# A change to a kernel

A Trainium2 kernel in raw Bass. Each change is traced through the code before it is run; then its result is given, and at the end why.

## The inputs

From the reference program:

~~~python
kernel_name = 'mk_prb_d1_jaxref_r4_38b7f1'
~~~

The reference program's inputs, by name, type and shape:

~~~text
L0_attn_x: float32 [2, 2048, 256]
L0_attn_time_decay: float32 [256]
L0_attn_time_first: float32 [256]
L0_attn_key_w: float32 [256, 256]
L0_attn_value_w: float32 [256, 256]
L0_attn_recep_w: float32 [256, 256]
L0_attn_out_w: float32 [256, 256]
L0_ffn_gate_w: float32 [8, 256]
L0_ffn_gate_b: float32 [8]
L0_ffn_w1: float32 [8, 256, 256]
L0_ffn_b1: float32 [8, 256]
L0_ffn_w3: float32 [8, 256, 256]
L0_ffn_b3: float32 [8, 256]
L0_ffn_w2: float32 [8, 256, 256]
L0_ffn_b2: float32 [8, 256]
L0_ffn_ws1: float32 [512, 256]
L0_ffn_bs1: float32 [512]
L0_ffn_ws3: float32 [512, 256]
L0_ffn_bs3: float32 [512]
L0_ffn_ws2: float32 [256, 512]
L0_ffn_bs2: float32 [256]
~~~

## The kernel

This version passes the check below. Parts that the changes do not touch are left out, as marked.

~~~python
from contextlib import ExitStack
import concourse.bass as bass
from concourse import mybir
F32 = mybir.dt.float32
F32R = mybir.dt.float32r
BF16 = mybir.dt.bfloat16
I32 = mybir.dt.int32
ALU = mybir.AluOpType
ACT = mybir.ActivationFunctionType
AX_X = mybir.AxisListType.X
ds = bass.ds
P = 128
B, T, C = 2, 2048, 256
TOK = B * T
E, TOPK = 8, 2
FF, SF = 256, 512
KC = C // P
KS = SF // P
TIMES = 256
STEP = B * TIMES
NSTEP = T // TIMES
Q = STEP // P
NT = TOK // P
HALF = TIMES // P
WALL = 2 * FF + C
# ... lines 26 to 31 stand in the diff
BATCH = 8
class At:
# ... lines 34 to 41 left out
    def uses(self, bufs):
        assert self.n % bufs == 0
        return self.u * (self.n // bufs) + self.r // bufs
    def buf(self, bufs):
        return self.r % bufs
def at_least(eng, sem, value):
    if isinstance(value, int) and value <= 0:
        return
    eng.wait_ge(sem, value)
class Own:
    def __init__(self, eng, sem):
        self.eng, self.sem, self.n = eng, sem, 0
    def mark(self, ins):
        ins.then_inc(self.sem, 1)
        self.n += 1
    def wait(self):
        self.eng.wait_ge(self.sem, self.n)
    def link(self, ins):
        self.mark(ins)
        self.wait()
class OwnIn:
    def __init__(self, eng, sem, at, per, done=0):
        self.eng, self.sem, self.base, self.per, self.n = eng, sem, at.i * per + done, per, 0
    def mark(self, ins):
        ins.then_inc(self.sem, 1)
        self.n += 1
    def wait(self):
        self.eng.wait_ge(self.sem, self.base + self.n)
    def link(self, ins):
        self.mark(ins)
# ... lines 72 to 78 stand in the diff
    nw_d = nc.dram_tensor("first_rows", (2 * E, 2 * FF), F32, kind="Internal").ap()
    y_d = nc.dram_tensor("expert_rows", (TILES * P, C), F32, kind="Internal").ap()
    with ExitStack() as kept:
        def sb(name, shape, dt, stack=kept, side=None):
            return stack.enter_context(nc.sbuf_tensor(name, shape, dt, side=side))
        ident = sb("ident", [P, P], F32)
        slots = sb("slots", [P, TOPK, NT], I32)
        gates = sb("gates", [P, TOPK, NT], F32)
        tile_tok = sb("tile_tok", [P, TILES], I32)
        tile_exp = sb("tile_exp", [P, TILES], I32)
        vec_tf = sb("vec_tf", [P, KC], F32)
        vec_td = sb("vec_td", [P, KC], F32)
        y_stored = [kept.enter_context(nc.semaphore(f"y_stored{b}")) for b in range(2)]
        coef_stored = kept.enter_context(nc.semaphore("coef_stored"))
        with ExitStack() as experts:
            y = [sb(f"y{b}", [P, 2, C], F32, experts, "right") for b in range(2)]
# ... lines 95 to 107 stand in the diff
            vr_hi, vr_lo = (sb(f"vr_{s}", [P, KC, 2 * C], F32R) for s in ("hi", "lo"))
            col_hi0 = sb("col_hi0", [P, KC, STEP], F32R)
# ... lines 110 to 130 stand in the diff
                route_sync(sp)
                experts_sync(sp)
# ... lines 133 to 148 left out
            @block.vector
            def _(dve):
# ... lines 151 to 158 stand in the diff
        def bank(name, shape):
            return ctx.enter_context(nc.psum_tensor(name, shape, F32))
        def sem(name):
            return kept.enter_context(nc.semaphore(name))
        NX, NN = 4, 4
# ... lines 164 to 172 left out
        std = [sb(f"std{b}", [P, Q], F32) for b in range(2)]
        rstd = [sb(f"rstd{b}", [P, Q], F32) for b in range(2)]
        early = sb("early", [P, 1], F32)
        gw = sb("gw", [P, KC, E], F32)
# ... lines 177 to 188 stand in the diff
        lane = sb("lane", [P, P], F32)
        desc_i = sb("desc_i", [P, E], I32)
        desc = sb("desc", [P, E], F32)
        logits = sb("logits", [P, NT, E], F32)
        score = maps[0][:].rearrange("p (j e) -> p j e", e=E)
# ... lines 194 to 198 left out
        mask = sb("mask", [P, E, NT], BF16)
# ... lines 200 to 211 left out
        after = [t[:].rearrange("p q c -> p (q c)").bitcast(BF16) for t in xin]
# ... lines 213 to 230 left out
        s_small = sem("s_small")
# ... lines 232 to 243 left out
        s_wlo = sem("s_wlo")
# ... lines 245 to 252 left out
        s_Lg = sem("s_Lg")
        s_LT = sem("s_LT")
# ... lines 255 to 265 stand in the diff
        s_mask = sem("s_mask")
        s_cnt = sem("s_cnt")
# ... lines 268 to 272 left out
        s_tok = sem("s_tok")
# ... lines 274 to 277 left out
        HIGH, LOW, LESS = 6, 2, 12
# ... lines 279 to 294 left out
        def split_lo(dve, i):
            dve.wait_ge(s_whi, i + 1)
            hi, lo = (w[:, i, :] for w in w_parts)
            nc.vector.tensor_tensor(lo, lo.bitcast(F32), hi.bitcast(F32), ALU.subtract).then_inc(s_wlo, 1)
        def sync(sp):
# ... lines 300 to 305 left out
            def load_w(i):
                sp.dma_start(w_parts[1][:, i, :].bitcast(F32), wv[ds(i, 1)].rearrange("o p n -> p (o n)")
                             ).then_inc(s_w[i], 16)
            load_x(At(0, 0, NSTEP))
            sp.dma_start(gw[:], gate_w).then_inc(s_small, 16)
# ... lines 311 to 317 stand in the diff
                    sp.wait_ge(s_negz, 1)
                    sp.dma_start(w_neg[0:E, :], w_first).then_inc(s_negl, 16)
            def step(a):
# ... lines 321 to 323 left out
                for b in range(B):
                    sp.dma_start(xnv[ds(a.i, 1), :, b, :, :].rearrange("o p h c -> p (o h) c"),
                                 xn[a.buf(NN)][:, b * HALF:(b + 1) * HALF, 1:C + 1]
                                 ).then_inc(s_xout[a.buf(NN)], 16)
                if a.i + SOON >= NSTEP:
                    load_w(a.i + SOON - NSTEP)
            for i in range(NSTEP):
# ... lines 331 to 343 stand in the diff
            own.n += 1
            nc.gpsimd.memset(w_neg[:], 0.0).then_inc(s_negz, 1)
            own.mark(nc.gpsimd.memset(ident[:], 0.0))
            own.wait()
            nc.gpsimd.affine_select(out=ident[:], in_=ident[:], compare_op=ALU.not_equal, fill=1.0,
                                    base=0, pattern=[[-1, P]], channel_multiplier=1).then_inc(s_const, 1)
            nc.gpsimd.affine_select(out=before_f[:], in_=ones_f[:], compare_op=ALU.is_gt, fill=0.0,
                                    base=0, pattern=[[1, P]], channel_multiplier=-1).then_inc(s_const, 1)
            nc.gpsimd.iota(lane_i[:], pattern=[[1, P]], base=0, channel_multiplier=0).then_inc(s_const, 1)
            nc.gpsimd.iota(base_i[:].rearrange("p (i b h) -> p i b h", b=B, h=HALF),
                           pattern=[[TIMES, NSTEP], [T, B], [P, HALF]], base=0,
                           channel_multiplier=0).then_inc(s_const, 1)
            nc.gpsimd.iota(row_i[:], pattern=[[0, 1]], base=0, channel_multiplier=1).then_inc(s_const, 1)
# ... lines 357 to 366 stand in the diff
            pool.dma_start(nw_d, w_neg[:]).then_inc(s_negd, 16)
            pool.wait_ge(s_negd, 16)
            pool.wait_ge(s_row1, 1)
# ... lines 370 to 375 stand in the diff
                nc.scalar.activation(std[a.buf(2)][:], var[a.buf(2)][:], ACT.Sqrt).then_inc(s_std, 1)
# ... lines 377 to 381 left out
            def step(a, more=True):
# ... lines 383 to 387 left out
                nc.scalar.activation(xT[a.i][:, 0, :], ps_T[a.buf(2)][0][:], ACT.Copy)
                nc.scalar.activation(xT[a.i][:, 1, :], ps_T[a.buf(2)][1][:], ACT.Copy).then_inc(s_xT, 1)
                if a.i > 0:
                    logit(a.plus(-1))
# ... lines 392 to 398 stand in the diff
            def exps(n, first_step, last_step):
                t = slice(first_step * Q, last_step * Q)
                act.wait_ge(s_shift, n + 1)
                nc.scalar.activation(score[:, t], work[:, t], ACT.Exp).then_inc(s_exp, 1)
# ... lines 403 to 416 left out
        def tensor(pe):
            def turn(a):
# ... lines 419 to 424 left out
                mm.then_inc(s_T, 1)
            def gate(a):
                pe.wait_ge(s_xT, a.i + 1)
                at_least(pe, s_Lg, a.i - 1)
                for k in range(KC):
                    mm = nc.tensor.matmul(ps_G[a.buf(2)][:], gw[:, k, :], xT[a.i][:, k, :],
                                          start=(k == 0), stop=(k == KC - 1))
                mm.then_inc(s_L, 1)
            def back(a):
                pe.wait_ge(s_Lg, a.i + 1)
                at_least(pe, s_Lc, a.i - 1)
                for q in range(Q):
                    mm = nc.tensor.transpose(ps_L[a.buf(2)][:, q, :], gated[a.buf(2)][:, q * P:(q + 1) * P],
# ... lines 438 to 444 stand in the diff
                if 0 < i <= NSTEP:
# ... lines 446 to 448 left out
            pe.wait_ge(s_mask, 3)
# ... lines 450 to 453 left out
            for n in range(PAIRS // BATCH):
# ... lines 455 to 462 left out
                mm.then_inc(s_hotmm, 1)
        def vector(dve):
            dve.wait_ge(s_const, 6)
            nc.vector.tensor_copy(lane[:], lane_i[:]).then_inc(s_lane, 1)
# ... lines 467 to 471 left out
            nc.vector.tensor_scalar(off127[:], row[:], float(P - 1), float(E), ALU.is_ge, ALU.mult
                                    ).then_inc(s_off, 1)
            dve.wait_ge(s_off, 1)
            nc.vector.tensor_scalar(row_of1[:], lane[:, 0:E], off127[:], None, ALU.add).then_inc(s_row1, 1)
# ... lines 476 to 483 stand in the diff
            nc.vector.memset(keep[:, :, 0:1], 0.0)
            PER = 2
            def measure(a):
                own = OwnIn(dve, s_stat, a, PER)
                dve.wait_ge(s_xin[a.buf(NX)], (a.uses(NX) + 1) * 32)
                for q in range(Q):
                    ins = nc.vector.bn_stats(stats[a.buf(2)][:, q, :], xin[a.buf(NX)][:, q, :])
                own.link(ins)
                dve.sem_inc(s_go, 1)
                for q in range(Q):
                    ins = nc.vector.bn_aggr(mv[a.buf(2)][:, q, :], stats[a.buf(2)][:, q, :])
# ... lines 495 to 499 left out
            def norm(a):
# ... lines 501 to 506 left out
                for q in range(Q):
                    ins = nc.vector.tensor_scalar(xn[a.buf(NN)][:, q, 0:C], xin[a.buf(NX)][:, q, :],
                                                  mv[a.buf(2)][:, q, 0:1], rstd[a.buf(2)][:, q:q + 1],
                                                  ALU.subtract, ALU.mult)
                ins.then_inc(s_xn, 1)
# ... lines 512 to 521 stand in the diff
            for i in range(NSTEP):
# ... lines 523 to 594 left out
            for n in range(PAIRS // BATCH):
# ... lines 596 to 614 left out
                nc.vector.tensor_tensor(hot_in[n % 2][:], part_b[:, 1, sl][:, None, :].broadcast_to([P, P, BATCH]),
                                        lane_b[:], ALU.is_equal).then_inc(s_hot, 1)
                dve.wait_ge(s_hott, n + 1)
                tj = n * BATCH % NT
                nc.vector.tensor_tensor(hot_tok[n % 2][:, 1], hot_tile[n % 2][:],
                                        base_b[:, tj:tj + BATCH][:, None, :].broadcast_to([P, TILES, BATCH]),
                                        ALU.mult).then_inc(s_hotd, 1)
            dve.wait_ge(s_hotmm, PAIRS // BATCH)
            own.link(nc.vector.tensor_copy(tok_f[:], ps_tok[:, 0, :]))
# ... lines 624 to 633 stand in the diff
        def bank(name, shape):
# ... lines 635 to 643 stand in the diff
        x_lo = [sb(f"x_lo{b}", [P, 2, KC, P], F32R) for b in range(2)]
        act1 = sb("act1", [P, 2, FF], F32)
        hid = sb("hid", [P, 2, FF], F32)
        h_hi = [sb(f"h_hi{b}", [P, 2, KC, P], F32R) for b in range(2)]
        h_lo = [sb(f"h_lo{b}", [P, 2, KC, P], F32R) for b in range(2)]
        s_p = sb("s_p", [P, KC, PIECE + 1], F32)
        s_b = sb("s_b", [P, KC, PIECE + 1], F32)
# ... lines 651 to 655 left out
        decay = sb("decay_t", [P, KC, PIECE], F32)
# ... lines 657 to 662 left out
        ps_y = [bank(f"ps_y{b}", [P, 2, C]) for b in range(2)]
# ... lines 664 to 673 left out
        c_hlo = sem("c_hlo")
# ... lines 675 to 680 stand in the diff
        c_wlo = sem("c_wlo")
# ... lines 682 to 685 left out
        t_carry = sem("t_carry")
# ... lines 687 to 697 left out
        def sync(sp):
# ... lines 699 to 711 left out
            sp.wait_ge(s_tok, 1)
# ... lines 713 to 715 left out
            for a in range(DUOS + 1):
# ... lines 717 to 723 left out
                if a == 1:
# ... lines 725 to 730 stand in the diff
                if a == 4 * LAST_V + 4:
                    assert (LAST_V - 1) % 2 == 0
                    sp.wait_ge(coef_stored, LAST_V * 16)
                    sp.dma_start(col0[:].rearrange("p k n -> p (k n)"), columns).then_inc(c_col, 16)
            sp.wait_ge(t_est, NPIECE * 16)
            sp.wait_ge(c_ld, len(loads) * 16)
        def gpsimd(pool):
# ... lines 738 to 746 left out
            def denominator(v):
# ... lines 748 to 755 left out
                nc.gpsimd.tensor_scalar(den[:], den[:], 1e-6, 2.0, ALU.add, ALU.mult).then_inc(t_den, 1)
            def factors(v):
                f = firsts[v % 2]
# ... lines 759 to 764 stand in the diff
                nc.gpsimd.tensor_tensor(lo[:], raw[:], hi[:].bitcast(F32), ALU.subtract).then_inc(c_wlo, 1)
            pool.wait_ge(s_tok, 1)
            for stored in s_xout:
                pool.wait_ge(stored, NSTEP // len(s_xout) * 32)
# ... lines 769 to 777 left out
            less_first(pool, LESS + 3)
            gather(4)
            gather(5)
            for a in range(DUOS):
# ... lines 782 to 787 stand in the diff
                    factors(v - 1)
                if r == 3 and v < NPIECE:
                    denominator(v)
            cut(1, col)
        def tensor(pe):
            def experts(a):
# ... lines 794 to 804 left out
            def three(out, hi, lo, e, cols, last):
                for k in range(KC):
                    for n, (x, w) in enumerate([(hi, w_hi), (hi, w_lo), (lo, w_hi)]):
                        mm = nc.tensor.matmul(out, x[:, k, :],
                                              w[:, ds(e, 1), k, cols].rearrange("p o n -> p (o n)"),
                                              start=(k == 0 and n == 0), stop=(last and k == KC - 1 and n == 2))
                return mm
            def up(a, es):
                if a < E // 2:
                    pe.wait_ge(s_wlo, 2 * KC * (a + 1))
                pe.wait_ge(c_xlo, a + 1)
                at_least(pe, c_h, a - 1)
                for t in range(tiles(a)):
                    mm = three(ps_g[a % 2][:, t, :], x_hi[a % 2][:, t], x_lo[a % 2][:, t], es[t],
                               slice(0, 2 * FF), True)
                mm.then_inc(c_g, 1)
            def turn_h(a):
                pe.wait_ge(c_h, a + 1)
                at_least(pe, c_hlo, a)
                for t in range(tiles(a)):
                    for k in range(KC):
                        mm = nc.tensor.transpose(ps_h[:, t, k, :], hid[:, t, k * P:(k + 1) * P], ident[:])
# ... lines 827 to 843 stand in the diff
            up(0, es[0])
            turn_x(2)
            es[1] = experts(1)
            up(1, es[1])
# ... lines 848 to 858 left out
        def scalar(act):
# ... lines 860 to 884 left out
            def halves(v):
# ... lines 886 to 892 left out
                nc.scalar.activation(decay[:], dif[:, 1], ACT.Relu).then_inc(t_sides, 1)
            def exps(v):
                f = firsts[v % 2]
                act.wait_ge(t_sides, v + 1)
                nc.scalar.activation(decay[:], decay[:], ACT.Exp, scale=-1.0).then_inc(t_exp, 1)
                if v == 0:
                    act.wait_ge(t_feed, 2)
                for c in range(KC):
                    nc.scalar.activation(f[:, 0, c, :], f[:, 0, c, :], ACT.Exp, scale=-1.0, bias=feed[:, c:c + 1])
                nc.scalar.activation(f[:, 1], f[:, 1], ACT.Exp, scale=-1.0).then_inc(t_exp_f, 1)
# ... lines 903 to 908 stand in the diff
            split_hi(act, HIGH + 3)
            cut_x(1)
            split_hi(act, HIGH + 4)
# ... lines 912 to 914 left out
            for a in range(DUOS):
# ... lines 916 to 926 left out
                if a > 0:
# ... lines 928 to 933 stand in the diff
                if a == DUOS - 2:
                    act.wait_ge(c_col, 16)
                    nc.scalar.activation(col[1][:], col0[:], ACT.Copy).then_inc(c_whi, 1)
            result(DUOS - 1)
        def vector(dve):
            def cut_x(a):
# ... lines 940 to 944 left out
                nc.vector.tensor_tensor(x_lo[a % 2][:, 0:n], ps_x[:, 0:n], x_hi[a % 2][:, 0:n].bitcast(F32),
                                        ALU.subtract).then_inc(c_xlo, 1)
# ... lines 947 to 981 left out
            def scan_b(v):
# ... lines 983 to 987 left out
                for c in range(KC):
                    ins = nc.vector.tensor_tensor_scan(out=s_b[:, c, 1:PIECE + 1], data0=decay[:, c, :],
                                                       data1=one[:].broadcast_to([P, PIECE]), initial=s_b[:, c, 0:1],
                                                       op0=ALU.mult, op1=ALU.add)
                ins.then_inc(t_bb, 1)
            def invert(v, i):
                c, h = divmod(i, 2)
                part = den[:, c, h * (PIECE // 2):(h + 1) * (PIECE // 2)]
                dve.wait_ge(t_den, v + 1)
# ... lines 997 to 1002 stand in the diff
            nc.vector.memset(s_b[:, :, 0:1], 0.0).then_inc(t_carry, 1)
            nc.vector.memset(s_p[:, :, 0:1], -10000.0)
            nc.vector.tensor_scalar(grow[:], vec_td[:], 0.0, None, ALU.max).then_inc(t_own, 1)
            dve.wait_ge(t_own, 1)
            nc.vector.tensor_scalar(feed[:], vec_td[:], -10000.0, None, ALU.add).then_inc(t_feed, 1)
            dve.wait_ge(t_feed, 1)
            nc.vector.tensor_scalar(feed[:], feed[:], 10000.0, 0.0, ALU.add, ALU.min).then_inc(t_feed, 1)
# ... lines 1010 to 1023 left out
            for a in range(DUOS):
# ... lines 1025 to 1043 left out
                if r == 2:
                    if v < NPIECE:
                        scan_b(v)
                    if 0 < v < NPIECE:
# ... lines 1048 to 1056 stand in the diff
        def bank(name, shape):
            return ctx.enter_context(nc.psum_tensor(name, shape, F32))
        def sem(name):
            return kept.enter_context(nc.semaphore(name))
# ... lines 1061 to 1064 left out
        xT = [col0, sb("col1", [P, KC, STEP], F32)]
        x_hi = [col_hi0, sb("col_hi1", [P, KC, STEP], F32R)]
        x_lo = [col_lo0, sb("col_lo1", [P, KC, STEP], F32R)]
        res = [sb(f"res{b}", [P, Q, C], F32) for b in range(2)]
# ... lines 1069 to 1074 stand in the diff
        th = sb("th", [P, KC, B, TIMES], F32)
        rw = sb("rw", [P, KC, B, TIMES], F32)
# ... lines 1077 to 1084 left out
        ps_w = [bank(f"ps_w{b}", [P, STEP]) for b in range(4)]
        b_xT = [sem(f"b_xT{b}") for b in range(2)]
        b_res = [sem(f"b_res{b}") for b in range(2)]
# ... lines 1088 to 1091 left out
        b_go = sem("b_go")
        b_whi = sem("b_whi")
# ... lines 1094 to 1100 stand in the diff
        b_rw = sem("b_rw")
        b_ahi = sem("b_ahi")
# ... lines 1103 to 1108 left out
        b_slo = sem("b_slo")
        b_o = sem("b_o")
# ... lines 1111 to 1117 stand in the diff
        LAST = At(NSTEP // 2 - 1, 1, 2)
        def steps(eng, body):
# ... lines 1120 to 1126 left out
        def sync(sp):
            def load_cols(a):
                at_least(sp, b_xhi, a.i - 2)
                at_least(sp, b_xlo, a.i - 2)
                sp.dma_start(xT[a.buf(2)][:].rearrange("p k n -> p (k n)"),
                             xT_d[:, ds(a.i, 1), :].rearrange("p o n -> p (o n)")).then_inc(b_xT[a.buf(2)], 16)
# ... lines 1133 to 1166 left out
        def gpsimd(pool):
            def gather(a):
                at_least(pool, b_slot, a.i * TOPK - TOPK)
                nc.gpsimd.tensor_copy(picked[a.buf(2)][:], slots[:, :, ds(a.i * Q, Q)]).then_inc(b_idx, 1)
                pool.wait_ge(b_idx, a.i + 1)
                pool.sem_inc(b_go, 1)
                for k in range(TOPK):
                    for q in range(Q):
                        pool.indirect_dma_start(
                            out=yg[a.buf(2)][:, k, q, :], out_offset=None, in_=y_d[:, :],
                            in_offset=bass.IndirectOffsetOnAxis(ap=picked[a.buf(2)][:, k, q:q + 1], axis=0)
                        ).then_inc(b_gath[a.buf(2)], 16)
            def cut(a):
                pool.wait_ge(b_xhi, a.i)
# ... lines 1181 to 1198 stand in the diff
                nc.tensor.matmul(out, w_hi, x_hi, start=start, stop=False)
                nc.tensor.matmul(out, w_hi, x_lo, start=False, stop=False)
                return nc.tensor.matmul(out, w_lo, x_hi, start=False, stop=stop)
            def columns(out, hi, lo, n0, xh, xl):
                for k in range(KC):
                    mm = three(out, hi[:, k, n0:n0 + P], lo[:, k, n0:n0 + P], xh[:, k, :], xl[:, k, :],
                               k == 0, k == KC - 1)
                return mm
            def values(a):
                at_least(pe, b_xlo, a.i)
                at_least(pe, b_a, a.i * MIX - MIX + 2)
                for m in range(KC):
                    mm = columns(ps_v[:, m, :], vr_hi, vr_lo, m * P, x_hi[a.buf(2)], x_lo[a.buf(2)])
                mm.then_inc(b_v, 1)
                at_least(pe, b_tanh, a.i)
                for m in range(KC):
                    mm = columns(ps_r[:, m, :], vr_hi, vr_lo, C + m * P, x_hi[a.buf(2)], x_lo[a.buf(2)])
                mm.then_inc(b_r, 1)
            def shared(a):
                for m in range(KS):
# ... lines 1219 to 1222 left out
                    columns(ps_w[m % 2 * 2][:], s13_hi, s13_lo, m * P, x_hi[a.buf(2)], x_lo[a.buf(2)])
                    columns(ps_w[m % 2 * 2 + 1][:], s13_hi, s13_lo, SF + m * P, x_hi[a.buf(2)],
# ... lines 1225 to 1236 stand in the diff
                    pe.wait_ge(b_h, a.i * KS + KS - 1)
                    for q in range(early):
# ... lines 1239 to 1244 left out
                for q in range(Q):
                    if q < early:
                        mm = hidden(q, KS - 1)
                    else:
                        mixed(q)
                        for m in range(KS):
                            mm = hidden(q, m)
                    mm.then_inc(b_o, 1)
# ... lines 1253 to 1256 left out
            def step(a, first, left):
                values(a)
                if first:
                    pe.wait_ge(e_yc, DUOS)
                    pe.wait_ge(b_wlo, 1)
                else:
                    outputs(a.plus(-1))
                shared(a)
# ... lines 1265 to 1270 stand in the diff
            def cut_x(a):
                act.wait_ge(b_xT[a.buf(2)], (a.uses(2) + a.buf(2)) * 16)
                at_least(act, b_z, a.i * KS - KS)
                nc.scalar.activation(x_hi[a.buf(2)][:], xT[a.buf(2)][:], ACT.Copy).then_inc(b_xhi, 1)
# ... lines 1275 to 1315 left out
        def vector(dve):
# ... lines 1317 to 1343 left out
            def receive(a):
                dve.wait_ge(b_tanh, a.i + 1)
                at_least(dve, b_ahi, a.i)
                nc.vector.scalar_tensor_tensor(
                    out=rw[:].rearrange("p k b t -> p (k b t)"), in0=th[:].rearrange("p k b t -> p (k b t)"),
                    scalar=1.0, in1=part_a[:].rearrange("p k b t -> p (k b t)"), op0=ALU.add, op1=ALU.mult
                ).then_inc(b_rw, 1)
# ... lines 1351 to 1357 stand in the diff
                for q in (g % 2 * 2, g % 2 * 2 + 1):
                    ins = nc.vector.scalar_tensor_tensor(
                        out=res[buf][:, q, :], in0=yg[buf][:, k, q, :],
                        scalar=gates[:, k, ds(a.i * Q + q, 1)], in1=res[buf][:, q, :],
                        op0=ALU.mult, op1=ALU.add)
                if g % 2:
                    ins.then_inc(b_slot, 1)
            def add_outputs(a, q0=0, q1=Q):
                dve.wait_ge(b_slot, a.i * TOPK + TOPK)
                for q in range(q0, q1):
                    dve.wait_ge(b_o, a.i * Q + q + 1)
# ... lines 1369 to 1424 left out
def kernel(**inputs):
# ... lines 1426 to 1428 left out
    def get(name):
        return np.asarray(inputs[name])
# ... lines 1431 to 1436 left out
    bias = np.concatenate([get("L0_ffn_b1"), get("L0_ffn_b3")], axis=1)
    arrays = {
# ... lines 1439 to 1441 left out
        "wvr": np.concatenate([cols("L0_attn_value_w"), cols("L0_attn_recep_w")], axis=1),
        "wo": cols("L0_attn_out_w"),
        "gate_w": by_partition(cols("L0_ffn_gate_w")),
# ... lines 1445 to 1456 stand in the diff
    args = [nc.dram_tensor(k, v.shape, mybir.dt.from_np(v.dtype), kind="ExternalInput").ap()
# ... lines 1458 to 1462 left out
~~~

## The check

Each version is built for the chip and then run in the instruction-level simulator with its race detector on. The run must end, and the outputs must be finite and agree with the reference within bounds. A version can fail by a data race, a semaphore race, a deadlock, NaN or inf, wrong values, a read of memory that it has not written, or a refusal by the build. The simulator fills memory that was never written with NaN and refuses most reads of bytes that still belong to an earlier tile.

## Change 1, to the kernel above

~~~diff
--- before.py
+++ after.py
@@ -26,6 +26,7 @@
 TILES = TOK * TOPK // P + E - 1
 DUOS = -(-TILES // 2)
 EPS = 1e-5
+TERMS = 32
 PIECE = 256
 NPIECE = T // PIECE
 PAIRS = TOPK * NT
@@ -72,7 +73,7 @@
         self.wait()
     def close(self):
         assert self.n == self.per, (self.n, self.per)
-def build(nc, x, decay, first, wvr, wo, gate_w, gate_b, w_all, w_first, b_all, ws13, bs1, bs3, ws2, bs2, out):
+def build(nc, x, decay, first, wvr, wo, gate_w, gate_b, w_all, w_first, b_all, ws13, bs1, bs3, ws2, out):
     xn_d = nc.dram_tensor("xn_rows", (TOK, C), F32, kind="Internal").ap()
     xT_d = nc.dram_tensor("xn_columns", (P, NSTEP, KC * STEP), F32, kind="Internal").ap()
     tab_d = nc.dram_tensor("mix_tables", (T // PIECE, P, 3, KC, PIECE), F32, kind="Internal").ap()
@@ -95,13 +96,12 @@
             firsts1 = sb("firsts1", [P, 2, KC, PIECE], F32, experts, "right")
             w_hi = sb("w_hi", [P, E, KC, WALL], F32R, experts, "right")
             w_lo = sb("w_lo", [P, E, KC, WALL], F32R, experts, "right")
-            bias_hl = sb("bias_hl", [P, E, C], F32R, experts, "right")
-            ones2 = sb("ones2", [P, P], F32R, experts, "right")
+            terms = sb("terms", [P, NT, TERMS], F32, experts, "right")
             lane_i = sb("lane_i", [P, P], I32, experts, "right")
             row_of1 = sb("row_of1", [P, E], I32, experts, "right")
             route_sync, route_gpsimd, route_tensor, route_scalar, route_vector, placed = route(
-                nc, kept, x, first, decay, vec_tf, vec_td, gate_w, gate_b, w_all, w_first, nw_d, b_all, xn_d, xT_d, ident, slots, gates,
-                  tile_tok, tile_exp, w_hi, w_lo, bias_hl, ones2, lane_i, row_of1)
+                nc, kept, x, first, decay, vec_tf, vec_td, gate_w, gate_b, w_all, w_first, nw_d, xn_d, xT_d, ident, slots, gates,
+                  tile_tok, tile_exp, w_hi, w_lo, terms, lane_i, row_of1)
             raw_s13 = sb("raw_s13", [P, KC, 2 * SF], F32)
             raw_s2 = sb("raw_s2", [P, KS, C], F32)
             raw_o = sb("raw_o", [P, KC, C], F32)
@@ -110,21 +110,23 @@
             col_lo0 = sb("col_lo0", [P, KC, STEP], F32R)
             vec_b1 = sb("vec_b1", [P, KS], F32)
             vec_b3 = sb("vec_b3", [P, KS], F32)
-            row_b2 = sb("row_b2", [P, 4 * C], F32)
+            rows = sb("rows", [P, Q, C], F32)
+            gT = sb("gT", [P, NSTEP, P], F32R)
+            rows_b = sb("rows_b", [P, Q, C], F32R)
             col0 = sb("col0", [P, KC, STEP], F32)
             raw_vr = sb("raw_vr", [P, KC, 2 * C], F32, experts, "right")
+            rows_hi = sb("rows_hi", [P, Q, C], F32R, experts, "right")
             experts_sync, experts_gpsimd, experts_tensor, experts_scalar, experts_vector, over = run_experts(
                 nc, kept, placed, xn_d, y_d, y, y_stored, firsts1, coef_stored, tab_d, vec_tf, vec_td, ident, tile_tok, tile_exp, w_hi, w_lo,
-                        bias_hl, ones2, (raw_vr, vr_hi, vr_lo), (col0, col_hi0, col_lo0),
+                        terms, (rows, rows_hi, gT, rows_b), (raw_vr, vr_hi, vr_lo), (col0, col_hi0, col_lo0),
                         [(vec_b1[:], bs1), (vec_b3[:], bs3),
                          (raw_s13[:], ws13.rearrange("(k p) n -> p k n", p=P)),
                          (raw_o[:], wo.rearrange("(k p) n -> p k n", p=P)),
-                         (raw_s2[:], ws2.rearrange("(k p) n -> p k n", p=P)),
-                         (row_b2[:, 0:C], bs2.rearrange("(a n) -> a n", a=1).broadcast_to([P, C]))],
+                         (raw_s2[:], ws2.rearrange("(k p) n -> p k n", p=P))], b_all,
                         wvr.rearrange("(k p) n -> p k n", p=P), xT_d[:, 0, :])
         mix_sync, mix_gpsimd, mix_tensor, mix_scalar, mix_vector = mix(
             nc, kept, over, x, xT_d, y_d, y_stored, coef_stored, tab_d, out, slots, gates, vr_hi, vr_lo, raw_s13, raw_o, raw_s2,
-            col0, col_hi0, col_lo0, vec_b1, vec_b3, row_b2)
+            col0, col_hi0, col_lo0, vec_b1, vec_b3, gT, rows_b)
         with nc.Block() as block:
             @block.sync
             def _(sp):
@@ -151,8 +153,8 @@
                 route_vector(dve)
                 experts_vector(dve)
                 mix_vector(dve)
-def route(nc, kept, x, first, decay, vec_tf, vec_td, gate_w, gate_b, w_all, w_first, nw_d, b_all, xn_d, xT_d, ident, slots, gates,
-          tile_tok, tile_exp, w_hi, w_lo, bias_hl, ones2, lane_i, row_of1):
+def route(nc, kept, x, first, decay, vec_tf, vec_td, gate_w, gate_b, w_all, w_first, nw_d, xn_d, xT_d, ident, slots, gates,
+          tile_tok, tile_exp, w_hi, w_lo, terms, lane_i, row_of1):
     with ExitStack() as ctx:
         def sb(name, shape, dt):
             return ctx.enter_context(nc.sbuf_tensor(name, shape, dt))
@@ -177,12 +179,9 @@
         gb = sb("gb", [E, 1], F32)
         w_neg = sb("w_neg", [2 * E, 2 * FF], F32)
         off127 = sb("off127", [P, 1], F32)
-        BR = E * C // P
-        b_raw = sb("b_raw", [P, BR], F32)
-        b_hi = sb("b_hi", [P, BR], F32R)
-        b_lo = sb("b_lo", [P, BR], F32R)
         ones_f = sb("ones_f", [P, P], F32)
-        pick2 = sb("pick2", [P, P], F32)
+        dense = sb("dense", [P, NT, E], F32)
+        dense_hi = sb("dense_hi", [P, NT, E], F32R)
         before_f = sb("before_f", [P, P], F32)
         ones = sb("ones", [P, P], BF16)
         before = sb("before", [P, P], BF16)
@@ -255,11 +254,7 @@
         s_Lc = sem("s_Lc")
         s_xout = [sem(f"s_xout{b}") for b in range(NN)]
         s_Tout = sem("s_Tout")
-        s_bzero = sem("s_bzero")
-        s_bhi = sem("s_bhi")
-        s_blo = sem("s_blo")
-        s_bias = sem("s_bias")
-        s_two = sem("s_two")
+        s_terms = sem("s_terms")
         s_dve = sem("s_dve")
         s_shift = sem("s_shift")
         s_exp = sem("s_exp")
@@ -311,7 +306,6 @@
             sp.dma_start(gb[:], gate_b.rearrange("(n a) -> n a", a=1)).then_inc(s_small, 16)
             sp.dma_start(vec_tf[:], first).then_inc(s_small, 16)
             sp.dma_start(vec_td[:], decay).then_inc(s_small, 16)
-            sp.dma_start(b_raw[:], b_all.rearrange("(p r) -> p r", p=P)).then_inc(s_small, 16)
             for i in range(1, NX):
                 load_x(At(0, i, NSTEP))
                 if i == 1:
@@ -331,13 +325,6 @@
                 step(At(0, i, NSTEP))
             for i in range(SOON, E * KC):
                 load_w(i)
-            sp.wait_ge(s_bhi, 1)
-            sp.wait_ge(s_blo, 1)
-            sp.wait_ge(s_bzero, 1)
-            bias = bias_hl[:].rearrange("h e n -> h (e n)").bitcast(F32)
-            sp.dma_start(bias[0:1, :].rearrange("o (p r) -> o p r", p=P), b_hi[:].bitcast(F32)).then_inc(s_bias, 16)
-            sp.dma_start(bias[1:2, :].rearrange("o (p r) -> o p r", p=P), b_lo[:].bitcast(F32)).then_inc(s_bias, 16)
-            sp.wait_ge(s_bias, 32)
         def gpsimd(pool):
             own = Own(pool, s_pool)
             nc.gpsimd.memset(ones_f[:], 1.0).then_inc(s_pool, 1)
@@ -357,10 +344,9 @@
             nc.gpsimd.iota(desc_i[:], pattern=[[-1, E]], base=E, channel_multiplier=0).then_inc(s_const, 1)
             for b in range(2):
                 nc.gpsimd.memset(gated[b], 0.0).then_inc(s_const, 1)
-            nc.gpsimd.memset(pick2[:], 0.0).then_inc(s_two, 1)
-            pool.wait_ge(s_two, 1)
-            nc.gpsimd.memset(pick2[0:2, :], 1.0).then_inc(s_two, 1)
-            nc.gpsimd.memset(bias_hl[:].bitcast(F32), 0.0).then_inc(s_bzero, 1)
+            nc.gpsimd.memset(terms[:], 0.0).then_inc(s_terms, 1)
+            pool.wait_ge(s_terms, 1)
+            nc.gpsimd.memset(terms[:, :, 3 * E:3 * E + 2], 1.0).then_inc(s_terms, 1)
             pool.wait_ge(s_negl, 16)
             nc.gpsimd.tensor_scalar(w_neg[:], w_neg[:], -1.0, None, ALU.mult).then_inc(s_neg, 1)
             pool.wait_ge(s_neg, 1)
@@ -370,6 +356,16 @@
             pool.wait_ge(s_xn, NSTEP - 1)
             for i in range(LESS):
                 less_first(pool, i)
+            pool.wait_ge(s_mask, 3)
+            nc.gpsimd.tensor_tensor(dense[:], score, mask[:].rearrange("p e j -> p j e"), ALU.mult
+                                    ).then_inc(s_terms, 1)
+            pool.wait_ge(s_terms, 3)
+            nc.gpsimd.tensor_copy(dense_hi[:], dense[:]).then_inc(s_terms, 1)
+            pool.wait_ge(s_terms, 4)
+            nc.gpsimd.tensor_tensor(terms[:, :, E:2 * E], dense[:], dense_hi[:].bitcast(F32), ALU.subtract)
+            for n in (0, 2):
+                ins = nc.gpsimd.tensor_copy(terms[:, :, n * E:(n + 1) * E], dense_hi[:].bitcast(F32))
+            ins.then_inc(s_terms, 1)
         def scalar(act):
             def root(a):
                 act.wait_ge(s_var, a.i + 1)
@@ -392,7 +388,7 @@
             def split(i):
                 split_hi(act, i)
             root(At(0, 0, NSTEP))
-            act.wait_ge(s_small, 80)
+            act.wait_ge(s_small, 64)
             act.wait_ge(s_const, 8)
             for i in range(NSTEP - 1):
                 step(At(0, i, NSTEP))
@@ -438,7 +434,7 @@
                                              ident[:])
                 mm.then_inc(s_LT, 1)
             pe.wait_ge(s_const, 6)
-            pe.wait_ge(s_small, 80)
+            pe.wait_ge(s_small, 64)
             for i in range(NSTEP + 2):
                 if i < NSTEP:
                     turn(At(0, i, NSTEP))
@@ -476,8 +472,6 @@
             nc.vector.tensor_copy(ones[:], ones_f[:])
             for b in range(NN):
                 nc.vector.memset(xn[b][:, :, C:C + 1], 1.0)
-            dve.wait_ge(s_two, 2)
-            nc.vector.tensor_copy(ones2[:], pick2[:])
             nc.vector.memset(keep[:], 1.0)
             nc.vector.tensor_copy(before[:], before_f[:]).then_inc(s_mask, 1)
             dve.wait_ge(s_mask, 1)
@@ -512,10 +506,6 @@
             def take(a):
                 dve.wait_ge(s_LT, a.i + 1)
                 nc.vector.tensor_copy(logits[:, ds(a.i * Q, Q), :], ps_L[a.buf(2)][:, :, 0:E]).then_inc(s_Lc, 1)
-            dve.wait_ge(s_small, 80)
-            nc.vector.tensor_copy(b_hi[:], b_raw[:]).then_inc(s_bhi, 1)
-            dve.wait_ge(s_bhi, 1)
-            nc.vector.tensor_tensor(b_lo[:], b_raw[:], b_hi[:].bitcast(F32), ALU.subtract).then_inc(s_blo, 1)
             def split(i):
                 split_lo(dve, i)
             measure(At(0, 0, NSTEP))
@@ -624,10 +614,10 @@
             own.link(nc.vector.tensor_tensor(tok_f[:], ps_tok[:, 1, :], tok_f[:], ALU.add))
             nc.vector.tensor_scalar(tile_tok[:], tok_f[:], 0.0, float(TOK - 1), ALU.max, ALU.min
                                     ).then_inc(s_tok, 1)
-        return sync, gpsimd, tensor, scalar, vector, (s_tok, s_xout, s_bias, s_Tout, s_wlo,
+        return sync, gpsimd, tensor, scalar, vector, (s_tok, s_xout, s_terms, s_Tout, s_wlo,
                                                    (LESS, HIGH, LOW), (less_first, split_hi, split_lo, store_columns))
 def run_experts(nc, kept, placed, xn_d, y_d, y, y_stored, firsts1, coef_stored, tab_d, vec_tf, vec_td, ident, tile_tok, tile_exp,
-                w_hi, w_lo, bias_hl, ones2, vr, col, loads, wvr, columns):
+                w_hi, w_lo, terms, bias, vr, col, loads, b_all, wvr, columns):
     with ExitStack() as ctx:
         def sb(name, shape, dt):
             return ctx.enter_context(nc.sbuf_tensor(name, shape, dt))
@@ -635,9 +625,12 @@
             return ctx.enter_context(nc.psum_tensor(name, shape, F32))
         def sem(name):
             return kept.enter_context(nc.semaphore(name))
-        s_tok, s_xout, s_bias, s_Tout, s_wlo, (LESS, HIGH, LOW), route_parts = placed
+        s_tok, s_xout, s_terms, s_Tout, s_wlo, (LESS, HIGH, LOW), route_parts = placed
         less_first, split_hi, split_lo, store_columns = route_parts
         raw_vr, col0 = vr[0], col[0]
+        rows, rows_hi, gT, rows_b = bias
+        row32 = sb("row32", [P, 1], I32)
+        is_lo = sb("is_lo", [P, 3], F32)
         NG = 4
         xg = [sb(f"xg{b}", [P, 2, C], F32) for b in range(NG)]
         x_hi = [sb(f"x_hi{b}", [P, 2, KC, P], F32R) for b in range(2)]
@@ -675,6 +668,16 @@
         c_y = sem("c_y")
         c_yc = sem("c_yc")
         c_ld = sem("c_ld")
+        c_turn = sem("c_turn")
+        c_gT = sem("c_gT")
+        c_zero = sem("c_zero")
+        c_rows = sem("c_rows")
+        c_rhi = sem("c_rhi")
+        c_iota = sem("c_iota")
+        c_mask = sem("c_mask")
+        c_own = sem("c_own")
+        c_rowsb = sem("c_rowsb")
+        A_ZERO, A_ROWS, A_HI, A_LO = 6, 8, 14, 16
         c_vr = sem("c_vr")
         c_col = sem("c_col")
         c_whi = sem("c_whi")
@@ -725,6 +728,10 @@
                     sp.wait_ge(s_Tout, NSTEP * 16)
                 if 0 < a <= len(loads):
                     sp.dma_start(*loads[a - 1]).then_inc(c_ld, 16)
+                if a == A_ROWS:
+                    sp.wait_ge(c_zero, 1)
+                    for q in range(Q):
+                        sp.dma_start(rows[TERMS * q:TERMS * q + 3 * E + 2, q, :], b_all).then_inc(c_rows, 16)
                 if a == 4 * LAST_V + 1:
                     sp.wait_ge(t_sides, NPIECE)
                     sp.dma_start(raw_vr[:], wvr).then_inc(c_vr, 16)
@@ -759,6 +766,14 @@
                 pool.wait_ge(t_rec, v + 1)
                 nc.gpsimd.tensor_tensor(f, f, den[:, None].broadcast_to([P, 2, KC, PIECE]),
                                         ALU.mult).then_inc(t_coef, 1)
+            def low_rows():
+                pool.wait_ge(c_rhi, 1)
+                pool.wait_ge(c_mask, 4)
+                nc.gpsimd.tensor_scalar(rows[:], rows[:], is_lo[:, 1:2], None, ALU.mult)
+                nc.gpsimd.tensor_scalar(rows_hi[:], rows_hi[:].bitcast(F32), is_lo[:, 2:3], None, ALU.mult
+                                        ).then_inc(c_own, 1)
+                pool.wait_ge(c_own, 1)
+                nc.gpsimd.tensor_tensor(rows_b[:], rows[:], rows_hi[:].bitcast(F32), ALU.add).then_inc(c_rowsb, 1)
             def cut(n, parts):
                 raw, hi, lo = parts
                 pool.wait_ge(c_whi, n + 1)
@@ -782,6 +797,12 @@
                 v, r = divmod(a, 4)
                 if a + AHEAD < DUOS:
                     gather(a + AHEAD)
+                if a == A_ZERO:
+                    pool.wait_ge(s_Tout, NSTEP * 16)
+                    nc.gpsimd.memset(rows[:], 0.0).then_inc(c_zero, 1)
+                    nc.gpsimd.iota(row32[:], pattern=[[0, 1]], base=0, channel_multiplier=1).then_inc(c_iota, 1)
+                if a == A_LO:
+                    low_rows()
                 if r == 1 and v == NPIECE:
                     cut(0, vr)
                 if r == (1 if v == NPIECE else 2) and 0 < v <= NPIECE:
@@ -827,17 +848,21 @@
                 mm.then_inc(c_th, 1)
             def down(a, es):
                 pe.wait_ge(c_hlo, a + 1)
+                if a < 2:
+                    pe.wait_ge(c_gT, a + 1)
                 at_least(pe, c_yc, a - 1)
                 for t in range(tiles(a)):
-                    three(ps_y[a % 2][:, t, :], h_hi[a % 2][:, t], h_lo[a % 2][:, t], es[t],
-                          slice(2 * FF, WALL), False)
-                    mm = nc.tensor.matmul(ps_y[a % 2][:, t, :], ones2[:],
-                                          bias_hl[:, ds(es[t], 1), :].rearrange("p o n -> p (o n)"),
-                                          start=False, stop=True)
+                    mm = three(ps_y[a % 2][:, t, :], h_hi[a % 2][:, t], h_lo[a % 2][:, t], es[t],
+                               slice(2 * FF, WALL), True)
                 mm.then_inc(c_y, 1)
             es = {}
             pe.wait_ge(s_tok, 1)
-            pe.wait_ge(s_bias, 32)
+            pe.wait_ge(s_terms, 5)
+            for i in range(NSTEP):
+                mm = nc.tensor.transpose(ps_y[i // 4][:].rearrange("p t c -> p (t c)")[:, i % 4 * P:(i % 4 + 1) * P],
+                                         terms[:, i * Q:(i + 1) * Q, :].rearrange("p q n -> p (q n)"), ident[:])
+                if i % 4 == 3:
+                    mm.then_inc(c_turn, 1)
             turn_x(0)
             turn_x(1)
             es[0] = experts(0)
@@ -903,6 +928,10 @@
             split_hi(act, HIGH)
             split_hi(act, HIGH + 1)
             act.wait_ge(s_tok, 1)
+            for h in range(2):
+                act.wait_ge(c_turn, h + 1)
+                nc.scalar.activation(gT[:, 4 * h:4 * h + 4, :].rearrange("p j n -> p (j n)"),
+                                     ps_y[h][:].rearrange("p t c -> p (t c)"), ACT.Copy).then_inc(c_gT, 1)
             halves(0)
             split_hi(act, HIGH + 2)
             cut_x(0)
@@ -928,6 +957,10 @@
                     result(a - 1)
                 if r == 0 and 0 < v < NPIECE:
                     halves(v)
+                if a == A_HI:
+                    act.wait_ge(c_rows, 16 * Q)
+                    act.wait_ge(c_zero, 1)
+                    nc.scalar.activation(rows_hi[:], rows[:], ACT.Copy).then_inc(c_rhi, 1)
                 if a == DUOS - 4:
                     act.wait_ge(c_vr, 16)
                     nc.scalar.activation(vr[1][:], raw_vr[:], ACT.Copy).then_inc(c_whi, 1)
@@ -997,6 +1030,14 @@
                 ins = nc.vector.reciprocal(part, part)
                 if i == 2 * KC - 1:
                     ins.then_inc(t_rec, 1)
+            def low_mask():
+                own = Own(dve, c_mask)
+                dve.wait_ge(c_iota, 1)
+                own.link(nc.vector.tensor_scalar(row32[:], row32[:], TERMS - 1, None, ALU.bitwise_and))
+                nc.vector.tensor_scalar(is_lo[:, 0:1], row32[:], float(3 * E + 1), None, ALU.is_equal)
+                own.link(nc.vector.tensor_scalar(is_lo[:, 1:2], row32[:], float(2 * E), None, ALU.is_ge))
+                own.link(nc.vector.tensor_tensor(is_lo[:, 1:2], is_lo[:, 1:2], is_lo[:, 0:1], ALU.subtract))
+                own.mark(nc.vector.tensor_scalar(is_lo[:, 2:3], is_lo[:, 1:2], -2.0, 1.0, ALU.mult, ALU.add))
             dve.wait_ge(s_tok, 1)
             nc.vector.memset(zero[:], 0.0)
             nc.vector.memset(one[:], 1.0)
@@ -1048,9 +1089,11 @@
                         invert(v - 1, 3)
                 if r == 3 and v < LAST_V:
                     differences(v + 1)
-        return sync, gpsimd, tensor, scalar, vector, (c_y, c_yc, c_wlo)
+                if a == A_ZERO + 2:
+                    low_mask()
+        return sync, gpsimd, tensor, scalar, vector, (c_y, c_yc, c_wlo, c_gT, c_rowsb)
 def mix(nc, kept, over, x, xT_d, y_d, y_stored, coef_stored, tab_d, out, slots, gates, vr_hi, vr_lo, raw_s13, raw_o, raw_s2,
-        col0, col_hi0, col_lo0, vec_b1, vec_b3, row_b2):
+        col0, col_hi0, col_lo0, vec_b1, vec_b3, gT, rows_b):
     with ExitStack() as ctx:
         def sb(name, shape, dt):
             return ctx.enter_context(nc.sbuf_tensor(name, shape, dt))
@@ -1069,6 +1112,7 @@
         yg = [sb(f"yg{b}", [P, TOPK, Q, C], F32) for b in range(2)]
         picked = [sb(f"rows{b}", [P, TOPK, Q], I32) for b in range(2)]
         sa = sb("sa", [P, KC * B, TIMES + 1], F32)
+        g_now = [sb(f"g_now{b}", [P, P], F32R) for b in range(2)]
         table = [sb(f"table{b}", [P, 3, KC, TIMES], F32) for b in range(2)]
         part_a = sb("part_a", [P, KC, B, TIMES], F32)
         part_v = sb("part_v", [P, KC, B, TIMES], F32)
@@ -1094,7 +1138,7 @@
         b_wlo = sem("b_wlo")
         b_xhi = sem("b_xhi")
         b_xlo = sem("b_xlo")
-        b_xb = sem("b_xb")
+        b_gc = sem("b_gc")
         b_v = sem("b_v")
         b_r = sem("b_r")
         b_tanh = sem("b_tanh")
@@ -1111,7 +1155,7 @@
         b_fin = sem("b_fin")
         b_a = sem("b_a")
         b_slot = sem("b_slot")
-        e_y, e_yc, e_wlo = over
+        e_y, e_yc, e_wlo, e_gT, e_rows = over
         xv = x.rearrange("b (i h p) c -> i p b h c", h=HALF, p=P)
         ov = out.rearrange("b (i h p) c -> i p b h c", h=HALF, p=P)
         MIX = 5
@@ -1181,18 +1225,19 @@
                 at_least(pool, b_z, a.i * KS - KS)
                 nc.gpsimd.tensor_tensor(x_lo[a.buf(2)][:], xT[a.buf(2)][:], x_hi[a.buf(2)][:].bitcast(F32),
                                         ALU.subtract).then_inc(b_xlo, 1)
-            def bias(a):
-                pool.wait_ge(b_res[a.buf(2)], (a.uses(2) + 1) * 32)
-                nc.gpsimd.tensor_tensor(res[a.buf(2)][:], res[a.buf(2)][:],
-                                        row_b2[:, None, 0:C].broadcast_to([P, Q, C]), ALU.add).then_inc(b_xb, 1)
+            def pick(a):
+                at_least(pool, b_o, a.i * Q - Q)
+                nc.gpsimd.tensor_copy(g_now[a.buf(2)][:], gT[:, ds(a.i, 1), :].rearrange("p o n -> p (o n)")
+                                      ).then_inc(b_gc, 1)
             def step(a, first, left):
-                bias(a)
+                pick(a)
                 if left > 0:
                     cut(a.plus(1))
                     gather(a.plus(1))
             for b in range(2):
                 pool.wait_ge(y_stored[b], (DUOS + 1 - b) // 2 * 16)
             gather(At(0, 0, 2))
+            pool.wait_ge(e_gT, 2)
             steps(pool, step)
         def tensor(pe):
             def three(out, w_hi, w_lo, x_hi, x_lo, start, stop):
@@ -1225,12 +1270,15 @@
                             x_lo[a.buf(2)]).then_inc(b_z, 1)
             def outputs(a, last=False):
                 def mixed(q):
+                    nc.tensor.matmul(ps_w[q][:, 0:C], g_now[a.buf(2)][:], rows_b[:, q, :],
+                                     start=True, stop=False)
                     for k in range(KC):
                         three_rows(ps_w[q][:, 0:C], a_hi, a_lo, k, slice(q * P, (q + 1) * P), o_hi, o_lo,
-                                   k == 0, False)
+                                   False, False)
                 def hidden(q, m):
                     return three_rows(ps_w[q][:, 0:C], s_hi, s_lo, m, slice(q * P, (q + 1) * P), s2_hi, s2_lo,
                                       False, m == KS - 1)
+                pe.wait_ge(b_gc, a.i + 1)
                 pe.wait_ge(b_alo, a.i + 1)
                 early = 2 if last else 0
                 if last:
@@ -1265,6 +1313,7 @@
                 if first:
                     pe.wait_ge(b_wlo, 3)
             pe.wait_ge(e_wlo, 2)
+            pe.wait_ge(e_rows, 1)
             steps(pe, step)
             outputs(LAST, last=True)
         def scalar(act):
@@ -1351,7 +1400,7 @@
             def experts(a, g):
                 buf, k = a.buf(2), g // 2
                 if g == 0:
-                    dve.wait_ge(b_xb, a.i + 1)
+                    dve.wait_ge(b_res[buf], (a.uses(2) + 1) * 32)
                     dve.wait_ge(b_gath[buf], (a.uses(2) + 1) * 16 * TOPK * Q)
                 if g == 2:
                     dve.wait_ge(b_slot, a.i * TOPK + 1)
@@ -1445,12 +1494,11 @@
         "gate_b": get("L0_ffn_gate_b"),
         "w_all": np.concatenate([np.concatenate([up[:, 1:], bias[:, None]], axis=1), cols("L0_ffn_w2")], axis=2),
         "w_first": up[:, 0],
-        "b_all": get("L0_ffn_b2").reshape(-1),
+        "b_all": np.concatenate([get("L0_ffn_b2")] * 3 + [get("L0_ffn_bs2")[None]] * 2, axis=0),
         "ws13": np.concatenate([cols("L0_ffn_ws1"), cols("L0_ffn_ws3")], axis=1),
         "bs1": by_partition(get("L0_ffn_bs1")),
         "bs3": by_partition(get("L0_ffn_bs3")),
         "ws2": cols("L0_ffn_ws2"),
-        "bs2": get("L0_ffn_bs2"),
     }
     arrays = {k: np.ascontiguousarray(v) for k, v in arrays.items()}
     nc = bacc.Bacc("TRN2", target_bir_lowering=False, num_devices=1)
~~~

### Trace

1. Hunks in order:
- `TERMS = 32`; `bs2` leaves `build`.
- `bias_hl`, `ones2` leave the right stack; `terms [P,32,32]` enters. `row_b2` becomes `rows`, with `gT`, `rows_b` on the left and `rows_hi` on the right.
- Route: `b_raw/b_hi/b_lo/pick2` leave; `dense`, `dense_hi` enter. Five semaphores leave, `s_terms` enters, and `s_small` waits go 80 to 64.
- Route gpsimd builds `terms` from `score` and `mask`. SP bias copies, the DVE bias split and `ones2` go.
- Experts: nine semaphores, `row32`, `is_lo`, `low_rows`, `low_mask`; PE transposes `terms` through `ps_y`; ACT fills `gT`; `down` loses its bias matmul.
- Mix: `g_now`, `b_gc`, `pick`; `mixed` opens with a bias matmul; DVE waits on `b_res`.
- Host: `b_all` becomes 26 rows by 256.

2. `s_small`: `gw`, `gb`, `vec_tf`, `vec_td` give 4 x 16 = 64, the value both ACT and PE now wait for. DVE loses its own wait but reads `vec_td` later. PE passes `s_small` 64 before any `back`, and DVE's `take` waits on `s_LT`. The order carries over, so this closes.

3. Does `s_terms` reach 5 in order? Memset gives 1, waited. The ones memset of columns 24:26 gives 2. `dense` gives 3, waited. `dense_hi` gives 4, waited. The low term and two copies end in 5. A count of 3 requires the ones memset too. The unmarked writes touch the same partitions on the same Q7 core, and each core takes instructions in sequence, so the final completion covers them. The Trainium skill (GPSIMD reference) warns only about partitions written by a different core; here every operand stays in its lane.

4. Arithmetic. Columns are 0:8 g_hi, 8:16 g_lo, 16:24 g_hi, 24:26 ones, the rest 0. `b_all` rows are b2, b2, b2, bs2, bs2, so 26 = 3*8+2, fitting `rows[32q:32q+26, q, :]`. In `low_mask`, column 0 marks row 25. Column 1 is (row >= 16) minus that, so 16..24 and 26..31. Column 2 is 1-2m. `low_rows` gives rows - hi where m=1 and hi where m=0. So rows 0..15 are hi, 16..23 lo, 24 lo, 25 hi, and 26..31 zero. The sum is g_hi*b_hi + g_lo*b_hi + g_hi*b_lo + bs2_lo + bs2_hi. Correct.

5. Transposes: `terms[:, 4i:4i+4, :]` is 128 columns, so partition 32q+n of `gT[:, i]` holds term n of tile 4i+q. `rows_b[:, q, :]` is nonzero only in block q, since the memset covers the rest. The product selects tile q. Does `score*mask` equal `gates`? The normalisation lines are left out; this cannot be settled.

6. PSUM: i=0..3 fill `ps_y[0]` (4*128 fp32 = 2 KiB), i=4..7 `ps_y[1]`; `c_turn` is 1 then 2. ACT reads bank 0 while PE may write bank 1, which are different banks. `down(0)` waits `c_gT` 1 and `down(1)` waits 2, before overwriting. The PE starts after `s_tok`, the last DVE evacuation. The next group begins with `start=(k == 0 and n == 0)`. Closed.

7. Stop flags: `three(..., True)` closes each down group at k=1, n=2. In mix, the bias matmul has `start=True`, the k loop has `False, False`, and `hidden` stops at m=KS-1. One opener per bank. The new opener sits where the old k==0 matmul stood, so the waits before it still cover it.

8. Order of `rows`: pool at a=6 waits `s_Tout`, memsets, gives `c_zero` 1. SP at a=8 waits it and issues four DMAs, total 64. ACT at a=14 waits 16*Q = 64 and copies, giving `c_rhi`. Pool at a=16 waits `c_rhi` and `c_mask` 4 (marks 1, 2, 3, 4; issued by DVE at a=8 after `c_iota`). Then `c_own`, then `c_rowsb`. DUOS = 36, so all trips exist. `rows` is overwritten only after ACT read it. No cycle: each wait points to an earlier trip.

9. Start-up cycle? ACT waits `c_turn`, PE waits `s_terms` 5, pool waits `s_mask` 3 after `less_first(0..11)`. ACT has issued `split_hi(HIGH)` and `HIGH+1` by then; pool's twelve items preceded this in the old order too. DVE reaches `s_mask` without `terms`. No printed edge closes a cycle.

10. Lifetime of `score`, `mask`, `dense`: pool reads them with no later DVE wait on `s_terms`. After `s_tok` DVE memsets `zero`, `one`, `s_b`, `s_p`, which lie in reused left memory. Do they meet `dense` or `score`? From raw_s13 the persistent part is 8+4+2+8+4+4+4+4+4+4 = 46 KiB, and `s_p` starts about 28 KiB above that, near 74 KiB. The positions of route tensors depend on omitted lines, so an overlap is possible but not shown. Whether DVE reuses `maps[0]` within route is also left out.

11. `gT` lies about 34 to 38 KiB above that base and ACT writes it early, after `s_tok` and `c_turn` but with no wait on `s_Tout` or the last `s_xout`. If `xT` or `xn` of route lies there, the store DMA would race. `rows` right beside it does wait for `s_Tout`. The allocation lines 164 to 172 and 200 to 211 are left out, so this stays the open risk.

12. Mix: `pick(a)` waits `b_o >= 4a-4`, so outputs 0..a-2 are done and `g_now[a%2]` is free. PE issues outputs(a-2) in step a-1, which needs `cut(a-1)`, issued in pool step a-2. No cycle. PE waits `b_gc >= a+1` and `e_rows` 1; pool waits `e_gT` 2. DVE waits `b_res` at 32 per use directly before its first `res` read at g=0.

13. Legality: F32R operands `g_now` and `rows_b` are each written as F32R. Pool touches SBUF only. `bitwise_and` runs in place on int32 with an integer 31; raw-bit mode is exact per the Trainium skill (DVE scalar operands page). The names `rows0/rows1` of `picked` differ from `rows`. Semaphores grow by 5. Experts space grows by about 8192 + 16 left and -512 right; the total cannot be formed.

14. Weighing: the counts, PSUM order, algebra and buffer reuse all close. The riskiest new access is the early ACT write of `gT`, guarded by `act.wait_ge(c_turn, h + 1)`. Next are the pool reads of route tensors unordered with DVE's memsets, then space. None is shown to fail, so the forecast is a pass, with a data race as the leading alternative.

Verdict before the run: it passes the check (chance of passing: 62 in 100).

### Result

The version failed with a data race.

~~~text
RaceCondition: Single-core race (core 0)
WRITE(s_b) without proper synchronization with prior op READ(dense_hi) which is Pool instruction #37, but this WRITE is only synchronized with Pool instructions through #19.
Prior Instruction I-507 :  PL TensorCopy out=[dt.float32@terms_set+16:[[1024, 128], [32, 32], [1, 8]]] in=[dt.float32@dense_hi_set:[[256, 128], [1, 256]]]  update:S[s_terms]++1
Current Instruction I-8103 : DVE Memset out=[dt.float32@s_b_set:[[514, 128], [257, 2]]] mode=Const constant=0  update:S[t_carry]++1
~~~

## Why change 1 failed

Another version passed the same check. Against the failing version:

~~~diff
--- before.py
+++ after.py
@@ -1039,6 +1039,7 @@
                 own.link(nc.vector.tensor_tensor(is_lo[:, 1:2], is_lo[:, 1:2], is_lo[:, 0:1], ALU.subtract))
                 own.mark(nc.vector.tensor_scalar(is_lo[:, 2:3], is_lo[:, 1:2], -2.0, 1.0, ALU.mult, ALU.add))
             dve.wait_ge(s_tok, 1)
+            dve.wait_ge(s_terms, 5)
             nc.vector.memset(zero[:], 0.0)
             nc.vector.memset(one[:], 1.0)
             nc.vector.memset(s_b[:, :, 0:1], 0.0).then_inc(t_carry, 1)
~~~

The change makes Pool read route tensors late. It waits `pool.wait_ge(s_mask, 3)`, then builds `dense`, `dense_hi` and `terms`. The message's prior instruction I-507 is the `n == 2` copy: output offset 16 is `2 * E`, source `dense_hi`, update `s_terms`.

`dense_hi` lives in route's `ctx`, whose left-side space the expert phase reuses. DVE enters that phase on `dve.wait_ge(s_tok, 1)`. DVE itself increments `s_tok`, after token work fed by PE; no printed link in that chain needs `s_terms`. I-8103, `nc.vector.memset(s_b[:, :, 0:1], 0.0)`, may therefore write bytes that Pool still reads. The message confirms both halves: the two ranges conflict, and DVE is synchronized with Pool only through #19, while the read is #37.

The deciding rule, from the message, is that reused bytes need an order between the old read and the new write. PE has one (`pe.wait_ge(s_terms, 5)`), and ACT gets it through `c_turn`; DVE has neither.

The repair's `dve.wait_ge(s_terms, 5)` is a cure. Five needs every increment, the last on I-507 itself. A chip is exposed too: the Trainium skill's architecture page calls unsynchronised access by two engines a real hazard. If Pool lagged, zeros could enter the gate terms; how often is not run.

The trace in hindsight. Step 10 reached the place and let it go. It noted that Pool reads "with no later DVE wait on `s_terms`" and listed `s_b` among the DVE memsets, then ended with "an overlap is possible but not shown". It took an unproved overlap as harmless, although an unordered write into a released stack is what the race detector tests. Printed code gives the missing edge: Pool's new block hangs on `s_mask`, its end is announced only by `s_terms`, and only PE waits for that. The exact address of `dense_hi` was not computable, but the missing edge deserved first rank.

Step 14 then called the ACT write of `gT` the riskiest access. The passing version adds no wait there, and the checker accepts it, so step 11's suspicion was not a fault the check finds.

The recounts hold: 46 KiB persistent, `s_p` near 74 KiB, `s_terms` ending at 5, five more semaphores.

To carry over. When a change gives an engine late work on tensors of a phase whose space is reused, check that each engine writing the same bytes in the next phase is ordered behind that work, for instance by a wait, directly or through a chain, for that work's last increment. Being ordered behind its own last instruction is not enough.
